# A change to a kernel

A Trainium2 kernel in raw Bass. Each change is traced through the code before it is run; then its result is given, and at the end why.

## The inputs

The reference program's inputs, by name, type and shape:

~~~text
L0_attn_x: float32 [4, 1024, 512]
L0_attn_Wq: float32 [512, 512]
L0_attn_Wk: float32 [512, 512]
L0_attn_Wv: float32 [512, 512]
L0_attn_Wo: float32 [512, 512]
L0_ffn_gate_cp: float32 [8134]
L0_ffn_up_cp: float32 [8134]
L0_ffn_down_cp: float32 [8134]
~~~

## The kernel

This version passes the check below. Parts that the changes do not touch are left out, as marked.

~~~python
from contextlib import ExitStack
import concourse.bass as bass
from concourse import mybir
ALU = mybir.AluOpType
ACT = mybir.ActivationFunctionType
AX = mybir.AxisListType
F32 = mybir.dt.float32
F32R = mybir.dt.float32r
F16 = mybir.dt.float16
P = 128
EPS = 1e-5
BANK = 512
WINDOW = 8
FEATURES = 8 + WINDOW
XN_SCALE = 2.0 ** 11
FEATURE_SCALE = 2.0 ** 8
MOMENT_SCALE = 2.0 ** -6
BOX = 40
CELLS = 16
Z_SCALE = 2.0 ** 7
# ... lines 21 to 25 left out
def held(engine, value):
    return value if isinstance(value, int) else engine.snap(value)
def attention_block(nc, x, wq, wk, wvT, wo, x1, raw_ctrl, unit_ctrl, unit_coef, job_in, s_dram, d_dram,
                    c_gate, c_up, c_out, features, feats, ffn_in, ident16):
    B, S, E = x.shape
    K = E // P
# ... lines 32 to 36 left out
    GATE, UP, DOWN, MOMENT = range(4)
    KF = unit_coef.shape[1] // 2
    UCOLS = unit_coef.shape[3]
    UNIT_STEPS = 9
    JOBS, JCOLS = job_in.shape[0] // B, job_in.shape[4]
# ... lines 42 to 44 left out
    with ExitStack() as ctx:
        def sb(name, shape, dt):
            return ctx.enter_context(nc.sbuf_tensor(name, shape, dt))
        def psum(name, shape, dt):
            return ctx.enter_context(nc.psum_tensor(name, shape, dt))
        def sem(name):
            return ctx.enter_context(nc.semaphore(name))
# ... lines 52 to 70 left out
        sums = sb("sums", [P, JOBS, JCOLS], F32)
        job_out = sb("job_out", [P, JOBS, 2, JCOLS], F16)
        units = sb("units", [P, 2, 5, UCOLS], F32)
# ... lines 74 to 82 left out
        stats = sb("stats", [P, 2, 6], F32)
# ... lines 84 to 96 left out
        ybank = psum("ybank", [P, 2, BANK], F32)
        tbank = psum("tbank", [P, 2, BANK], F32)
# ... lines 99 to 149 left out
        z_banks = [ybank[:, 1, :], ybank[:, 0, :]]
# ... lines 151 to 370 left out
        def _(act):
# ... lines 372 to 391 left out
            def body(b, more):
# ... lines 393 to 424 left out
                for t in range(NT):
# ... lines 426 to 428 left out
                    act.activation(y_n[:, t % 2, :], ybank[:, t % 2, :], ACT.Copy,
                                   scale=yr[:, t, 1:2]).then_inc(y_normed, 1)
# ... lines 431 to 448 left out
        def _(dve):
# ... lines 450 to 478 left out
            def mirror_lo(b, m):
                dve.wait_ge(tb_done, b * TB + m + 1)
                dve.tensor_copy(ga_lo[:, m + 1:K, m * P:(m + 1) * P],
                                tbank[:, 1, 0:(K - 1 - m) * P].rearrange("p (c n) -> p c n", n=P)).then_inc(tb_lo, 1)
            def job_lo(b, k):
                dve.wait_ge(job_hi_done, b * JOBS + k + 1)
                scale = DOWN if k < 4 else MOMENT
                dve.scalar_tensor_tensor(out=job_out[:, k, 1], in0=sums[:, k], scalar=wscale[:, scale:scale + 1],
                                         in1=job_out[:, k, 0], op0=ALU.mult, op1=ALU.subtract).then_inc(job_ready, 1)
# ... lines 488 to 492 left out
            def body(b, more):
                for m in range(K):
                    evac_lo(b, 1, m, tu_hi, tu_lo, 0, 1.0)
                    dve.wait_ge(tb_done, b * TB + K + m)
                    dve.tensor_copy(xT_lo[:, m, :], tbank[:, 1, :].bitcast(F16)).then_inc(tb_lo, 1)
# ... lines 498 to 503 left out
                for m in range(K + 1):
# ... lines 505 to 508 left out
                    if m >= 1:
# ... lines 510 to 513 left out
                        dve.tensor_scalar(ga_hi[:, m - 1, :], e, srec[:, m - 1:m], None,
                                          ALU.mult).then_inc(a_hi_done, 1)
# ... lines 516 to 535 left out
                for t in range(NT + 1):
                    if t < NT:
                        n = held(dve, b * NT + t + 1)
                        dve.wait_ge(y_done, n)
                        dve.bn_stats(ystats[:, t % 2, :], ybank[:, t % 2, :]).then_inc(y_bn, 1)
# ... lines 541 to 566 left out
            def scales():
# ... lines 568 to 575 left out
                dve.tensor_scalar(c_gate[:], expo[:, GATE:GATE + 1], power_of_two(-12) / Z_SCALE, None,
                                  ALU.mult).then_inc(scale_step, 1)
                dve.tensor_tensor(c_gu[:], expo[:, GATE:GATE + 1], expo[:, UP:UP + 1], ALU.mult).then_inc(scale_step, 1)
                dve.wait_ge(scale_step, 5)
                dve.tensor_scalar(wscale[:, GATE:UP + 1], rexpo[:, GATE:UP + 1], power_of_two(12), None,
                                  ALU.mult).then_inc(scale_step, 1)
                dve.tensor_scalar(wscale[:, DOWN:DOWN + 1], rexpo[:, DOWN:DOWN + 1], power_of_two(7), None,
                                  ALU.mult).then_inc(scale_step, 1)
                dve.tensor_scalar(wscale[:, MOMENT:MOMENT + 1], rexpo[:, DOWN:DOWN + 1], power_of_two(13), None,
                                  ALU.mult).then_inc(scale_step, 1)
                dve.tensor_scalar(c_up[:], rexpo[:, GATE:GATE + 1], power_of_two(-17) / Z_SCALE, None,
                                  ALU.mult).then_inc(scale_step, 1)
                dve.tensor_scalar(c_out[:], c_gu[:], expo[:, DOWN:DOWN + 1], power_of_two(-2),
                                  ALU.mult, ALU.mult).then_inc(scale_step, 1)
# ... lines 590 to 605 left out
        def _(pe):
            def product(out, l_hi, l_lo, r_hi, r_lo, start, stop):
                pe.matmul(out, l_hi, r_hi, start=start, stop=False)
                pe.matmul(out, l_hi, r_lo, start=False, stop=False)
                return pe.matmul(out, l_lo, r_hi, start=False, stop=stop)
            def mirror(b, m):
# ... lines 612 to 615 left out
                for part, src in ((0, ga_hi), (1, ga_lo)):
                    for c in range(m + 1, K):
                        mm = pe.transpose(tbank[:, part, (c - m - 1) * P:(c - m) * P],
                                          f32(src[:, m, c * P:(c + 1) * P]), ident32[:])
                mm.then_inc(tb_done, 1)
            def gram(b, m):
                for t in range(NT):
# ... lines 623 to 625 left out
                    mm = product(chain[:, m, 0:E - m * P], xn_hi[:, t, c], xn_lo[:, t, c],
                                 xn_hi[:, t, m * P:E], xn_lo[:, t, m * P:E], t == 0, t == NT - 1)
                mm.then_inc(chain_done, 1)
            def first_gram():
                for t in range(NT):
                    pe.wait_ge(xn_ready, t + 1)
                    for m in range(K):
                        c = slice(m * P, (m + 1) * P)
                        mm = product(chain[:, m, 0:E - m * P], xn_hi[:, t, c], xn_lo[:, t, c],
                                     xn_hi[:, t, m * P:E], xn_lo[:, t, m * P:E], t == 0, t == NT - 1)
                        if t == NT - 1:
                            mm.then_inc(chain_done, 1)
# ... lines 638 to 644 left out
            def square(m, hi, lo, r_hi, r_lo, ready):
                for k in range(K):
# ... lines 647 to 649 left out
                    mm = product(chain[:, m, :], hi(k)[:, c], lo(k)[:, c], r_hi(k), r_lo(k), k == 0, k == K - 1)
                mm.then_inc(chain_done, 1)
# ... lines 652 to 655 left out
            def token_features(m, tile):
# ... lines 657 to 660 left out
            def body(b, more):
                for m in range(K):
# ... lines 663 to 672 left out
                    for part, src in ((0, xn_hi), (1, xn_lo)):
                        for t in range(NT):
                            mm = pe.transpose(tbank[:, part, :].bitcast(F16)[:, t * P:(t + 1) * P],
                                              src[:, t, m * P:(m + 1) * P], ident16[:])
                    mm.then_inc(tb_done, 1)
# ... lines 678 to 693 left out
                if not more:
                    pe.wait_ge(feats.z_ready, XR)
                for t in range(NT):
# ... lines 697 to 699 left out
                    for k in range(K):
                        if t == 0:
                            pe.wait_ge(lo_done, b * EVACS + 3 * K + k + 1)
                        mm = product(ybank[:, t % 2, :], xT_hi[:, k, c], xT_lo[:, k, c], m_hi[:, k, :],
                                     m_lo[:, k, :], k == 0, k == K - 1)
                    mm.then_inc(y_done, 1)
# ... lines 706 to 717 left out
class TokenFeatures:
    def __init__(self, ctx, nc, K, tiles, spilled):
        def sb(name, shape, dt):
            return ctx.enter_context(nc.sbuf_tensor(name, shape, dt))
        def sem(name):
            return ctx.enter_context(nc.semaphore(name))
        E = K * P
        self.K, self.Q, self.spilled = K, 4, spilled
# ... lines 726 to 751 left out
        self.h_ready = sem("h_ready")
        self.hT_done = sem("hT_done")
        self.hT_copied = sem("hT_copied")
# ... lines 755 to 760 stand in the diff
    def spill(self, sp, first, last, g, buf=0):
        if first == 0:
# ... lines 763 to 769 stand in the diff
        pool.memset(self.heps[:], EPS).then_inc(self.const_ready, 1)
        pool.wait_ge(self.const_ready, 2)
    def scale(self, pool, m):
        n = held(pool, m + 1)
        pool.wait_ge(self.h_mv, n)
        pool.tensor_tensor(self.hr[:, 0:1], self.hmv[:, 1:2], self.heps[:], ALU.add).then_inc(self.h_eps, 1)
        pool.wait_ge(self.h_eps, n)
        pool.tensor_tensor(self.hr[:, 1:2], self.hr[:, 0:1], self.hmhalf[:], ALU.pow).then_inc(self.h_rstd, 1)
    def high(self, act, m):
        act.wait_ge(self.h_normed, m + 1)
# ... lines 780 to 791 stand in the diff
                           scale=Z_SCALE / (XN_SCALE * FEATURE_SCALE)).then_inc(self.z_hi_done, 1)
    def stats(self, dve, m, slot, count):
        n = held(dve, m + 1)
        dve.wait_ge(self.ln_loaded[slot], count * 16)
        dve.bn_stats(self.hstats[:], self.x_ln[:, slot, :]).then_inc(self.h_bn, 1)
        dve.wait_ge(self.h_bn, n)
        dve.memset(self.hcarrier[:], 0.0)
        dve.bn_aggr(self.hmv[:], self.hstats[:]).then_inc(self.h_mv, 1)
    def norm(self, dve, m, slot):
        dve.wait_ge(self.h_rstd, m + 1)
        dve.tensor_scalar(self.xn[:, 0, :], self.x_ln[:, slot, :], self.hmv[:, 0:1], self.hr[:, 1:2],
                          ALU.subtract, ALU.mult).then_inc(self.h_normed, 1)
    def low(self, dve, m):
        dve.wait_ge(self.h_hi_done, m + 1)
        dve.scalar_tensor_tensor(out=self.h_lo[:], in0=self.xn[:, 0, :], scalar=XN_SCALE, in1=self.h_hi[:],
                                 op0=ALU.mult, op1=ALU.subtract).then_inc(self.h_ready, 1)
# ... lines 808 to 824 stand in the diff
            pe.wait_ge(self.z_ready, m)
        view = banks[1].bitcast(F16)
        for part, src in ((0, self.h_hi), (1, self.h_lo)):
            for k in range(self.K):
# ... lines 829 to 838 stand in the diff
                pe.matmul(out, feat[:, 0, k, cols], hT[:, 0, k, :], start=True, stop=False)
                pe.matmul(out, feat[:, 0, k, cols], hT[:, 1, k, :], start=False, stop=False)
                mm = pe.matmul(out, feat[:, 1, k, cols], hT[:, 0, k, :], start=False, stop=True)
            mm.then_inc(self.z_done, 1)
class FfnInputs:
    def __init__(self, ctx, nc, K, tiles):
        def sb(name, shape, dt):
            return ctx.enter_context(nc.sbuf_tensor(name, shape, dt))
        def sem(name):
            return ctx.enter_context(nc.semaphore(name))
        E = K * P
        self.half, self.tiles = tiles // 2, tiles
        self.s_twice = sb("s_twice", [P, 2, self.half, 2, P], F16)
        self.s_low = sb("s_low", [P, 2, self.half, 2, P], F16)
# ... lines 853 to 857 left out
        self.z_loaded = [[sem(f"z_loaded{p}{h}") for h in range(2)] for p in range(2)]
    def weights_under(self, K, E):
        T, down = self.tiles, self.down
# ... lines 861 to 866 left out
    def load_units(self, sp, s_dram, rows):
        for side in range(2):
            sp.dma_start(self.s_twice[0:rows, side], s_dram[0, side]).then_inc(self.s_loaded, 16)
            sp.dma_start(self.s_twice[rows:2 * rows, side], s_dram[0, side]).then_inc(self.s_loaded, 16)
            sp.dma_start(self.s_low[0:rows, side], s_dram[1, side]).then_inc(self.s_loaded, 16)
            sp.dma_start(self.s_low[rows:2 * rows, side], s_dram[1, side]).then_inc(self.s_loaded, 16)
# ... lines 873 to 880 stand in the diff
    TOK = 512
    Q = TOK // P
    GROUPS = N // TOK
    I = ffn_in.tiles
    HALF = I // 2
    KF = K * FEATURES
    STEPS = GROUPS * I
    GATE, UP = range(2)
    RING = 4
    AHEAD = 6
    INTERS = 4
# ... lines 892 to 897 left out
    with ExitStack() as ctx:
        def sb(name, shape, dt):
            return ctx.enter_context(nc.sbuf_tensor(name, shape, dt))
        def psum(name, shape, dt):
            return ctx.enter_context(nc.psum_tensor(name, shape, dt))
        def sem(name):
            return ctx.enter_context(nc.semaphore(name))
        x_res = sb("x_res2", [P, 2, E], F32)
        s_twice, s_low, z_loaded = ffn_in.s_twice, ffn_in.s_low, ffn_in.z_loaded
        z = [ffn_in.z0, ffn_in.z1]
        hidden = [sb(f"act{n}", [P, I, 2 * TOK], F16) for n in range(2)]
# ... lines 909 to 914 left out
        gated = sb("gated", [P, 2, TOK], F32)
        inter = sb("inter", [P, INTERS, TOK], F32)
        mom_hi = sb("mom_hi", [P, 2, TOK], F16)
        mom_lo = sb("mom_lo", [P, 2, TOK], F16)
        y = sb("y", [P, 2, E], F32)
        ostats = sb("ostats", [P, 2, 6], F32)
# ... lines 921 to 930 stand in the diff
        up_done = sem("up_done")
        silu_done = sem("silu_done")
        inter_done = sem("inter_done")
        inter_hi_done = sem("inter_hi_done")
        inter_ready = sem("inter_ready")
        mom_done = sem("mom_done")
# ... lines 937 to 939 left out
        y_act = sem("y_act")
        y_dve = sem("y_dve")
# ... lines 942 to 944 left out
        o_rstd = sem("o_rstd")
        o_mr = sem("o_mr")
        o_normed = sem("o_normed")
# ... lines 948 to 963 stand in the diff
                    back = 1 + (at + after) // I
                    if not isinstance(g, int) or g >= back:
                        yield g - back, q
        @block.sync
        def _(sp):
            def load_res(g, q):
                sp.dma_start(x_res[:, q % 2, :], x1_t[g * Q + q]).then_inc(res2_loaded[q], 16)
            def finish(g, q):
                sp.wait_ge(out_ready, held(sp, g * Q + q + 1))
                sp.dma_start(out_t[g * Q + q], x_res[:, q % 2, :]).then_inc(out_stored[q], 16)
            def reload(g, q):
                sp.wait_ge(out_stored[q], held(sp, g * 16 + 16))
                if q < 2:
                    load_res(g, q + 2)
                else:
# ... lines 979 to 988 stand in the diff
                    feats.load(sp, x1_t, m, (ahead + AHEAD + 2) % RING)
                if j == 2 and not (isinstance(g, int) and g == GROUPS - 1):
                    regroup(g + 1, 1 - par, count)
                for i in range(4 * j, 4 * j + 4):
                    for before, q in outputs(g, i, 2):
                        finish(before, q)
                        reload(before, q)
# ... lines 996 to 1000 left out
            for b in range(I // PER):
                sp.dma_start(w_box[:, b * PER:(b + 1) * PER], d_dram[b][:, 0:PER]).then_inc(ffn_in.down_loaded, 16)
                for c in range(2):
                    bank, quarter = (2 * b + c) // 4, (2 * b + c) % 4
# ... lines 1005 to 1013 left out
            for q in range(Q):
                sp.wait_ge(out_stored[q], GROUPS * 16)
        @block.gpsimd
        def _(pool):
            def low(n, i, par):
                pool.wait_ge(inter_hi_done, held(pool, n + 1))
                pool.tensor_tensor(hidden[par][:, i, TOK:2 * TOK], inter[:, i % INTERS, :], hidden[par][:, i, 0:TOK],
                                   ALU.subtract).then_inc(inter_ready, 1)
            def o_scale(g, q):
                n = held(pool, g * Q + q + 1)
                pool.wait_ge(o_mv, n)
                pool.tensor_tensor(orr[:, q, 0:1], omv[:, q, 1:2], feats.heps[:], ALU.add).then_inc(o_eps, 1)
                pool.wait_ge(o_eps, n)
# ... lines 1027 to 1047 stand in the diff
            for q in range(Q):
                o_scale(GROUPS - 1, q)
        @block.scalar
        def _(act):
            def high(g, n, i, par):
                act.wait_ge(inter_done, n + 1)
                act.wait_ge(part_done, g * PARTS + (13 + i // 4))
# ... lines 1055 to 1061 stand in the diff
                act.activation(mom_hi[:, bank, :], mbank[bank][:], ACT.Copy, scale=MOMENT_SCALE).then_inc(mom_hi_done, 1)
            def y_out(g, q):
# ... lines 1064 to 1102 stand in the diff
            o_norm(GROUPS - 2, Q - 1)
            for q in range(Q):
                if q % 2 == 0:
                    y_out(GROUPS - 1, q)
                if q:
                    o_norm(GROUPS - 1, q - 1)
            o_norm(GROUPS - 1, Q - 1)
        @block.vector
        def _(dve):
            def product(n, i):
                dve.wait_ge(silu_done, n + 1)
# ... lines 1114 to 1120 stand in the diff
                dve.scalar_tensor_tensor(out=mom_lo[:, bank, :], in0=mbank[bank][:], scalar=MOMENT_SCALE,
                                         in1=mom_hi[:, bank, :], op0=ALU.mult, op1=ALU.subtract).then_inc(mom_ready, 1)
            def y_out(g, q):
# ... lines 1124 to 1130 stand in the diff
                dve.bn_stats(ostats[:, q % 2, :], y[:, q % 2, :]).then_inc(o_bn, 1)
                dve.wait_ge(o_bn, n)
                dve.memset(carrier2[:], 0.0)
                dve.bn_aggr(omv[:, q, :], ostats[:, q % 2, :]).then_inc(o_mv, 1)
            def o_finish(g, q):
                n = held(dve, g * Q + q + 1)
                dve.wait_ge(res2_loaded[q], held(dve, g * 16 + 16))
                dve.wait_ge(o_mr, n)
# ... lines 1139 to 1172 stand in the diff
            product(0, 0)
            product(1, 1)
            feats.turn_copy(dve, Q + 1, z_banks)
            feats.stats(dve, Q + 2, 2, 2)
            feats.z_low(dve, Q + 1, 1, z_banks)
# ... lines 1178 to 1182 left out
            for q in range(Q):
                if q % 2 == 1:
                    y_out(GROUPS - 1, q)
                o_stats(GROUPS - 1, q)
                if q:
                    o_finish(GROUPS - 1, q - 1)
            o_finish(GROUPS - 1, Q - 1)
        @block.tensor
# ... lines 1191 to 1207 stand in the diff
                pe.wait_ge(inter_ready, g * I + (2 * p + 2))
                if p < 2 and not (isinstance(g, int) and g == 0):
                    pe.wait_ge(mom_ready, g * 2 + p - 1)
                bank = mbank[p % 2]
                for part in range(2):
                    for col in range(4):
                        r, half = 2 * p + col // 2, col % 2
                        mm = pe.matmul(bank[32 * col:32 * col + 32], basis[:, r, 32 * half:32 * half + 32],
                                       hidden[par][:, r, part * TOK:(part + 1) * TOK],
                                       start=p < 2 and part == 0, stop=p >= I // 2 - 2 and part == 1)
                if p >= I // 2 - 2:
                    mm.then_inc(mom_done, 1)
# ... lines 1220 to 1234 stand in the diff
                    pe.matmul(out, hidden[par][:, r, high], box[:, 0], start=False, stop=False)
                    pe.matmul(out, hidden[par][:, r, high], box[:, 1], start=False, stop=False)
                    mm = pe.matmul(out, hidden[par][:, r, low], box[:, 0], start=False, stop=False)
                return mm
            def part(g, number, par):
                if isinstance(g, int) and g == 0 and number == 0:
                    pe.wait_ge(ffn_in.down_loaded, 12 * 16)
# ... lines 1242 to 1276 stand in the diff
                part(GROUPS - 1, number, 1)
def piece_grid(n_ctrl, n_samples, r):
    import numpy as np
# ... lines 1280 to 1285 left out
def piece_powers(step, r, seg, later):
# ... lines 1287 to 1289 left out
    half = P // 2
# ... lines 1291 to 1295 left out
    return np.concatenate(np.split(a, parts, axis=-1), axis=0)
def phase_order(n_ctrl, n_samples, K):
    import numpy as np
    step = (n_ctrl - 1.0) / (n_samples - 1)
    units = n_samples // (K * P)
# ... lines 1301 to 1303 left out
def column_order(n_ctrl, n_samples, hidden, shift=17):
# ... lines 1305 to 1313 left out
def box_units(order, cols, base, n_ctrl, n_samples):
    import numpy as np
    inner = order.size
    at = np.arange(cols.size) % P
    rel = (segments(inner * cols[:, None] + np.arange(inner), n_ctrl, n_samples) - base[cols][:, None])
    fits, cell = np.ones((4, inner), bool), np.zeros((4, inner), np.int64)
    for j in range(4):
        before, after = rel[at < box_low(j)], rel[at >= box_low(j) + BOX]
# ... lines 1322 to 1344 left out
    units = np.zeros((inner // P, P), np.int64)
# ... lines 1346 to 1363 left out
def moment_table(units, cell, cells, centre):
# ... lines 1365 to 1372 left out
    half = table.astype(np.float16)
    assert (half == table).all()
    return half.transpose(1, 0, 2)
def down_jobs(units, cols, base, cells, centre, n_ctrl, n_samples, batches):
# ... lines 1377 to 1390 left out
    at = np.arange(cols.size) % P
    m_points = np.zeros((2, P, 4, cols.size), np.int64)
    m_coef = np.zeros((2, P, 4, cols.size), np.float64)
    for j in range(4):
        low = box_low(j)
# ... lines 1396 to 1409 left out
        return np.concatenate([p for b in range(batches) for p in (w[b * per:b * per + per], m[2 * b:2 * b + 2])])
    return pieces(points, m_points), pieces(coef, m_coef).astype(np.float32)
def feature_tables(units, cols_of_x, K, n_ctrl, n_samples):
    import numpy as np
    order = units.ravel()
    T = order.size // P
# ... lines 1416 to 1419 left out
    for k in range(K):
# ... lines 1421 to 1425 left out
        for t in range(T):
            cols = ((t // 4 * 4 + np.arange(4)[:, None]) * P + 32 * (t % 4) + np.arange(32)).ravel()
            kinds, kind, count = np.unique(later[:, cols], axis=0, return_inverse=True, return_counts=True)
# ... lines 1429 to 1445 left out
    for k in range(K):
        feat[:, k] = feat[cols_of_x[k * P:(k + 1) * P] - k * P, k]
    feat *= FEATURE_SCALE
# ... lines 1449 to 1455 stand in the diff
    hidden = x.shape[2]
    x1 = nc.dram_tensor("x1", out.shape, F32, kind="Internal").ap()
    s_dram = nc.dram_tensor("unit_features", (2, 2, kf, unit_coef.shape[0], 2, unit_coef.shape[3]), F16,
# ... lines 1459 to 1465 stand in the diff
                               for name in ("c_gate", "c_up", "c_out")]
        feats = TokenFeatures(ctx, nc, hidden // P, tiles, z_spill)
        ffn_in = FfnInputs(ctx, nc, hidden // P, tiles)
        id16 = ctx.enter_context(nc.sbuf_tensor("ident16", [P, P], F16))
# ... lines 1470 to 1472 left out
def kernel(**inputs):
# ... lines 1474 to 1478 left out
    def dram(name, a):
        arrays[name] = np.ascontiguousarray(a)
        return nc.dram_tensor(name, arrays[name].shape, mybir.dt.from_np(arrays[name].dtype), kind="ExternalInput").ap()
    x = np.asarray(inputs["L0_attn_x"])
    hidden = x.shape[-1]
    cps = [np.asarray(inputs[f"L0_ffn_{n}_cp"]) for n in ("gate", "up", "down")]
    n_ctrl = cps[0].shape[0]
    ffn = 4 * hidden
    K, I = hidden // P, ffn // P
    order = phase_order(n_ctrl, ffn * hidden, K)
# ... lines 1489 to 1494 stand in the diff
    def chunks(a, n):
        return np.stack(np.split(a, n, axis=-1))
    args = [
        dram("x", x[:, :, cols]), dram("wq", np.asarray(inputs["L0_attn_Wq"])[cols]),
        dram("wk", np.asarray(inputs["L0_attn_Wk"])[cols]), dram("wvT", np.asarray(inputs["L0_attn_Wv"])[cols].T),
# ... lines 1500 to 1512 left out
~~~

## The check

Each version is built for the chip and then run in the instruction-level simulator with its race detector on. The run must end, and the outputs must be finite and agree with the reference within bounds. A version can fail by a data race, a semaphore race, a deadlock, NaN or inf, wrong values, a read of memory that it has not written, or a refusal by the build. The simulator fills memory that was never written with NaN and refuses most reads of bytes that still belong to an earlier tile.

## Change 1, to the kernel above

~~~diff
--- before.py
+++ after.py
@@ -755,6 +755,7 @@
         self.z_done = sem("z_done")
         self.z_hi_done = sem("z_hi_done")
         self.z_ready = sem("z_ready")
+        self.z_half_ready = sem("z_half_ready")
         self.z_spilled = [sem(f"z_spilled{h}") for h in range(2)]
     def load(self, sp, x1_t, m, slot):
         sp.dma_start(self.x_ln[:, slot, :], x1_t[m]).then_inc(self.ln_loaded[slot], 16)
@@ -763,7 +764,7 @@
             sp.wait_ge(self.z_ready, (g + 1) * self.Q)
         for n in range(first, last):
             half, k, part = n // (2 * self.K), n // 2 % self.K, n % 2
-            sp.dma_start(self.spilled[half, part, k].rearrange("f t n -> t f n"),
+            sp.dma_start(self.spilled[half, k, :, :, part].rearrange("f t n -> t f n"),
                          self.z_parts[buf][part][:, half * self.K + k, :]).then_inc(self.z_spilled[half], 16)
     def constants(self, pool):
         pool.memset(self.hmhalf[:], -0.5).then_inc(self.const_ready, 1)
@@ -780,12 +781,12 @@
         if not (isinstance(m, int) and m == 0):
             act.wait_ge(self.hT_done, m)
         act.activation(self.h_hi[:], self.xn[:, 0, :], ACT.Copy, scale=XN_SCALE).then_inc(self.h_hi_done, 1)
-    def z_high(self, act, m, q, groups_before, banks, buf=0):
+    def z_high(self, act, m, q, groups_before, banks, buf=0, halves=(0, 1)):
         K = self.K
-        if q == 0 and not (isinstance(groups_before, int) and groups_before == 0):
+        if halves[0] == 0 and q == 0 and not (isinstance(groups_before, int) and groups_before == 0):
             for half in range(2):
                 act.wait_ge(self.z_spilled[half], groups_before * self.SPILLS // 2 * 16)
-        for half in range(2):
+        for half in halves:
             act.wait_ge(self.z_done, m * 2 + half + 1)
             act.activation(self.z_parts[buf][0][:, half * K:(half + 1) * K, q * P:(q + 1) * P],
                            banks[half].rearrange("p (k n) -> p k n", n=P), ACT.Copy,
@@ -808,17 +809,17 @@
     def turn_copy(self, dve, m, banks):
         dve.wait_ge(self.hT_done, m + 1)
         dve.tensor_copy(self.hT[:].rearrange("p a k n -> p (a k n)"), banks[1].bitcast(F16)).then_inc(self.hT_copied, 1)
-    def z_low(self, dve, m, q, banks, buf=0):
+    def z_low(self, dve, m, q, banks, buf=0, halves=(0, 1)):
         K = self.K
         high, low_t = self.z_parts[buf]
-        for half in range(2):
+        for half in halves:
             dve.wait_ge(self.z_hi_done, m * 2 + half + 1)
             low = dve.scalar_tensor_tensor(out=low_t[:, half * K:(half + 1) * K, q * P:(q + 1) * P],
                                            in0=banks[half].rearrange("p (k n) -> p k n", n=P),
                                            scalar=Z_SCALE / (XN_SCALE * FEATURE_SCALE),
                                            in1=high[:, half * K:(half + 1) * K, q * P:(q + 1) * P],
                                            op0=ALU.mult, op1=ALU.subtract)
-        low.then_inc(self.z_ready, 1)
+            low.then_inc((self.z_half_ready, self.z_ready)[half], 1)
     def turn(self, pe, m, banks, ident):
         pe.wait_ge(self.h_ready, m + 1)
         if not (isinstance(m, int) and m == 0):
@@ -829,10 +830,13 @@
                 mm = pe.transpose(view[:, (part * self.K + k) * P:(part * self.K + k + 1) * P],
                                   src[:, k * P:(k + 1) * P], ident[:])
         mm.then_inc(self.hT_done, 1)
-    def products(self, pe, m, banks):
+    def products(self, pe, m, banks, halves=(0, 1)):
         feat, hT = self.feat, self.hT
-        pe.wait_ge(self.hT_copied, m + 1)
-        for half in range(2):
+        for half in halves:
+            if half == 0:
+                pe.wait_ge(self.hT_copied, m + 1)
+            elif halves == (1,):
+                pe.wait_ge(self.z_half_ready, m + 1)
             cols = slice(half * self.ZCOLS, (half + 1) * self.ZCOLS)
             for k in range(self.K):
                 out = banks[half][:, k * P:(k + 1) * P]
@@ -873,8 +877,11 @@
     def load_z(self, sp, feats, g, par, half):
         z = self.z0 if par == 0 else self.z1
         sp.wait_ge(feats.z_spilled[half], (g + 1) * feats.SPILLS // 2 * 16)
-        sp.dma_start(z[:, half * self.half:(half + 1) * self.half, :],
-                     feats.spilled[half].rearrange("a k f t n -> (a k f) t n")).then_inc(self.z_loaded[par][half], 16)
+        pairs = self.half // 2
+        for two in range(2):
+            sp.dma_start(z[64 * two:64 * two + 64, half * self.half:(half + 1) * self.half, :],
+                         feats.spilled[half][:, :, two * pairs:(two + 1) * pairs].rearrange("k f t a n -> (k f) (t a) n")
+                         ).then_inc(self.z_loaded[par][half], 16)
 def ffn_block(nc, x1, feats, ffn_in, d_dram, moments, c_gate, c_up, c_out, out, id16):
     N, E = x1.shape
     K = E // P
@@ -921,10 +928,14 @@
         omv = sb("omv", [P, Q, 2], F32)
         orr = sb("orr", [P, Q, 3], F32)
         carrier2 = sb("carrier2", [P, 1], F32)
-        gbank, ubank, tbank, zbank = [psum(n, [P, BANK], F32) for n in ("gbank", "ubank", "turned", "zbank")]
-        ybank = [psum(f"ybank{q}", [P, BANK], F32) for q in range(2)]
+        gbanks = [psum(f"gbank{e}", [P, BANK], F32) for e in range(2)]
+        ubanks = [psum(f"ubank{e}", [P, BANK], F32) for e in range(2)]
+        zbank, ybank = [psum(n, [P, BANK], F32) for n in ("zbank", "ybank")]
         mbank = [psum(f"mbank{q}", [P, BANK], F32) for q in range(2)]
-        z_banks = [zbank[:], tbank[:]]
+        z_banks = [zbank[:], zbank[:]]
+        last_outputs = [ybank, gbanks[0], ubanks[0], gbanks[1]]
+        def out_bank(g, q):
+            return last_outputs[q] if isinstance(g, int) and g == GROUPS - 1 else ybank
         res2_loaded = [sem(f"res2_loaded{q}") for q in range(Q)]
         out_stored = [sem(f"out_stored{q}") for q in range(Q)]
         gate_done = sem("gate_done")
@@ -948,16 +959,16 @@
         out_ready = sem("out_ready")
         block = ctx.enter_context(nc.Block())
         def schedule(engine, quad):
-            def group(g, par, count, made, begun, more):
+            def group(g, par, count, made, begun, more, owed):
                 for j in range(Q):
-                    quad(g, par, count, j, j < made, j < begun, more)
-            group(0, 0, 1, Q, Q, True)
-            group(1, 1, 1, Q, Q, True)
+                    quad(g, par, count, j, j < made, j < begun, more, j - 1 < made if j else owed)
+            group(0, 0, 1, Q, Q, True, False)
+            group(1, 1, 1, Q, Q, True, True)
             with engine.Fori(0, GROUPS // 2 - 2) as pair:
                 for par in range(2):
-                    group(2 * pair + (2 + par), par, pair + 2, Q, Q, True)
-            group(GROUPS - 2, 0, GROUPS // 2, 2, 1, False)
-            group(GROUPS - 1, 1, GROUPS // 2, 0, 0, False)
+                    group(2 * pair + (2 + par), par, pair + 2, Q, Q, True, True)
+            group(GROUPS - 2, 0, GROUPS // 2, 2, 1, False, True)
+            group(GROUPS - 1, 1, GROUPS // 2, 0, 0, False, False)
         def outputs(g, i, after):
             for at, q in EVAC_AT.items():
                 if (at + after) % I == i:
@@ -979,10 +990,10 @@
                     load_res(g + 1, q - 2)
             def regroup(g, par, loads_before):
                 for half in range(2):
-                    sp.wait_ge(z_loaded[1 - par][half], loads_before * 16)
+                    sp.wait_ge(z_loaded[1 - par][half], loads_before * 32)
                     feats.spill(sp, half * feats.SPILLS // 2, (half + 1) * feats.SPILLS // 2, g, 1 - par)
                     ffn_in.load_z(sp, feats, g, par, half)
-            def quad(g, par, count, j, made, begun, more):
+            def quad(g, par, count, j, made, begun, more, owed):
                 for ahead in ((0,), (1,), (2, 3), ())[j] if more else ():
                     m = g * Q + ahead + AHEAD + 2
                     sp.wait_ge(feats.h_normed, m - RING + 1)
@@ -1027,21 +1038,23 @@
                 pool.tensor_tensor(orr[:, q, 1:2], orr[:, q, 0:1], feats.hmhalf[:], ALU.pow).then_inc(o_rstd, 1)
                 pool.wait_ge(o_rstd, n)
                 pool.tensor_tensor(orr[:, q, 2:3], omv[:, q, 0:1], orr[:, q, 1:2], ALU.mult).then_inc(o_mr, 1)
-            def quad(g, par, count, j, made, begun, more):
-                for s in range(4):
-                    i = 4 * j + s
-                    n = g * I + i
-                    if not (isinstance(n, int) and n == STEPS - 1):
-                        low(n + 1, (i + 1) % I, par if i + 1 < I else 1 - par)
-                    for before, q in outputs(g, i, 1):
-                        o_scale(before, q)
-                    if s == 1 and begun:
-                        feats.scale(pool, g * Q + j + AHEAD + 1)
+            def low_pair(g, i, par):
+                for e in range(2):
+                    low(g * I + (i + 2 + e), (i + 2 + e) % I, par if i + 2 < I else 1 - par)
+            def quad(g, par, count, j, made, begun, more, owed):
+                low_pair(g, 4 * j, par)
+                if begun:
+                    feats.scale(pool, g * Q + j + AHEAD + 1)
+                for before, q in outputs(g, 4 * j, 0):
+                    o_scale(before, q)
+                if not (isinstance(g, int) and g == GROUPS - 1 and j == Q - 1):
+                    low_pair(g, 4 * j + 2, par)
             pool.sem_inc(part_done, 2 * PARTS)
             pool.sem_inc(y_act, 1)
             pool.sem_inc(y_dve, 1)
             feats.scale(pool, Q + 1)
             low(0, 0, 0)
+            low(1, 1, 0)
             feats.scale(pool, Q + 2)
             schedule(pool, quad)
             o_scale(GROUPS - 2, Q - 1)
@@ -1055,7 +1068,9 @@
                 act.copy(hidden[par][:, i, 0:TOK], inter[:, i % INTERS, :]).then_inc(inter_hi_done, 1)
             def silu_at(n, slot):
                 act.wait_ge(gate_done, n + 1)
-                act.activation(gated[:, slot % 2, :], gbank[:], ACT.Silu, scale=c_gate[:]).then_inc(silu_done, 1)
+                if not (isinstance(n, int) and n < 2):
+                    act.wait_ge(inter_done, n - 1)
+                act.activation(gated[:, slot % 2, :], gbanks[slot % 2][:], ACT.Silu, scale=c_gate[:]).then_inc(silu_done, 1)
             def moment_hi(g, bank):
                 act.wait_ge(mom_done, g * 2 + (bank + 1))
                 act.wait_ge(part_done, g * PARTS + (PARTS + (13, 16)[bank]))
@@ -1064,39 +1079,48 @@
                 act.wait_ge(part_done, held(act, g * PARTS + (2 * PARTS + 4 * q + 4)))
                 if not (isinstance(g, int) and g == 0 and q < 2):
                     act.wait_ge(out_ready, held(act, g * Q + (q - 1)))
-                act.activation(y[:, q % 2, :], ybank[0][:], ACT.Copy, scale=c_out[:]).then_inc(y_act, 1)
+                act.activation(y[:, q % 2, :], out_bank(g, q)[:], ACT.Copy, scale=c_out[:]).then_inc(y_act, 1)
             def o_norm(g, q):
                 act.wait_ge(o_rstd, held(act, g * Q + q + 1))
                 act.activation(y[:, q % 2, :], y[:, q % 2, :], ACT.Copy, scale=orr[:, q, 1:2]).then_inc(o_normed, 1)
-            def quad(g, par, count, j, made, begun, more):
-                for s in range(4):
-                    i = 4 * j + s
-                    n = g * I + i
-                    last = isinstance(n, int) and n >= STEPS - 2
-                    if not (last and n == STEPS - 1):
-                        if i + 1 < I:
-                            high(g, n + 1, i + 1, par)
-                        else:
-                            high(g + 1, n + 1, 0, 1 - par)
-                    if not last:
-                        silu_at(n + 2, (s + 2) % 4)
-                    for before, q in outputs(g, i, 0):
-                        if q % 2 == 0:
-                            y_out(before, q)
-                    for before, q in outputs(g, i, 2):
-                        o_norm(before, q)
-                    if i == 0 and not (isinstance(g, int) and g == 0):
-                        moment_hi(g - 1, 1)
-                    if i == I - 1:
-                        moment_hi(g, 0)
-                    if s == 0 and made:
-                        feats.high(act, g * Q + j + AHEAD)
-                    if s == 3 and made:
-                        feats.z_high(act, g * Q + j + AHEAD, (j + 2) % Q, g + 1, z_banks, par if j < 2 else 1 - par)
+            def silu_pair(g, i):
+                for e in range(2):
+                    silu_at(g * I + (i + 2 + e), i + 2 + e)
+            def high_pair(g, i, par):
+                for e in range(2):
+                    if i + 2 < I:
+                        high(g, g * I + (i + 2 + e), i + 2 + e, par)
+                    else:
+                        high(g + 1, g * I + (i + 2 + e), e, 1 - par)
+            def quad(g, par, count, j, made, begun, more, owed):
+                i, m = 4 * j, g * Q + j + AHEAD
+                for before, q in outputs(g, i, 0):
+                    if q % 2 == 0:
+                        y_out(before, q)
+                silu_pair(g, i)
+                if owed:
+                    feats.z_high(act, m - 1, (j + 1) % Q, g + 1, z_banks, 1 - par if j == 3 else par, (1,))
+                if made:
+                    feats.high(act, m)
+                high_pair(g, i, par)
+                if i == 0 and not (isinstance(g, int) and g == 0):
+                    moment_hi(g - 1, 1)
+                last = isinstance(g, int) and g == GROUPS - 1 and j == Q - 1
+                if not last:
+                    silu_pair(g, i + 2)
+                if made:
+                    feats.z_high(act, m, (j + 2) % Q, g + 1, z_banks, par if j < 2 else 1 - par, (0,))
+                for before, q in outputs(g, i + 2, 2):
+                    o_norm(before, q)
+                if not last:
+                    high_pair(g, i + 2, par)
+                if j == Q - 1:
+                    moment_hi(g, 0)
             silu_at(0, 0)
+            silu_at(1, 1)
             feats.high(act, Q + 1)
             high(0, 0, 0, 0)
-            silu_at(1, 1)
+            high(0, 1, 1, 0)
             feats.z_high(act, Q + 1, 1, 1, z_banks)
             schedule(act, quad)
             moment_hi(GROUPS - 1, 1)
@@ -1114,7 +1138,7 @@
                 dve.wait_ge(up_done, n + 1)
                 if not (isinstance(n, int) and n < INTERS):
                     dve.wait_ge(inter_ready, n - INTERS + 1)
-                dve.scalar_tensor_tensor(out=inter[:, i % INTERS, :], in0=ubank[:], scalar=c_up[:],
+                dve.scalar_tensor_tensor(out=inter[:, i % INTERS, :], in0=ubanks[i % 2][:], scalar=c_up[:],
                                          in1=gated[:, i % 2, :], op0=ALU.mult, op1=ALU.mult).then_inc(inter_done, 1)
             def moment_lo(g, bank):
                 dve.wait_ge(mom_hi_done, g * 2 + (bank + 1))
@@ -1124,7 +1148,7 @@
                 dve.wait_ge(part_done, held(dve, g * PARTS + (2 * PARTS + 4 * q + 4)))
                 if not (isinstance(g, int) and g == 0 and q < 2):
                     dve.wait_ge(out_ready, held(dve, g * Q + (q - 1)))
-                dve.tensor_scalar(y[:, q % 2, :], ybank[1][:], c_out[:], None, ALU.mult).then_inc(y_dve, 1)
+                dve.tensor_scalar(y[:, q % 2, :], out_bank(g, q)[:], c_out[:], None, ALU.mult).then_inc(y_dve, 1)
             def o_stats(g, q):
                 n = held(dve, g * Q + q + 1)
                 dve.wait_ge((y_act, y_dve)[q % 2], held(dve, g * 2 + (q // 2 + 2)))
@@ -1139,34 +1163,38 @@
                 dve.wait_ge(o_normed, n)
                 dve.scalar_tensor_tensor(out=x_res[:, q % 2, :], in0=y[:, q % 2, :], scalar=orr[:, q, 2:3],
                                          in1=x_res[:, q % 2, :], op0=ALU.subtract, op1=ALU.add).then_inc(out_ready, 1)
-            def quad(g, par, count, j, made, begun, more):
-                m = g * Q + j + AHEAD
+            def product_pair(g, i):
+                for e in range(2):
+                    product(g * I + (i + 2 + e), i + 2 + e)
+            def quad(g, par, count, j, made, begun, more, owed):
+                i, m = 4 * j, g * Q + j + AHEAD
                 loads = g + (1 + (j + AHEAD + 1) // RING)
-                for s in range(4):
-                    i = 4 * j + s
-                    n = g * I + i
-                    if s == 2 and made:
-                        feats.turn_copy(dve, m, z_banks)
-                    if not (isinstance(n, int) and n >= STEPS - 2):
-                        product(n + 2, i + 2)
-                    if i == 0 and not (isinstance(g, int) and g == 0):
-                        moment_lo(g - 1, 1)
-                    if i == I - 1:
-                        moment_lo(g, 0)
-                    for before, q in outputs(g, i, 0):
-                        if q % 2 == 1:
-                            y_out(before, q)
-                    for before, q in outputs(g, i, 1):
-                        o_stats(before, q)
-                    for before, q in outputs(g, i, 2):
-                        o_finish(before, q)
-                    if s == 0 and made:
-                        feats.norm(dve, m, (j + AHEAD) % RING)
-                        feats.low(dve, m)
-                    if s == 1 and begun:
-                        feats.stats(dve, m + 1, (j + AHEAD + 1) % RING, loads)
-                    if s == 3 and made:
-                        feats.z_low(dve, m, (j + 2) % Q, z_banks, par if j < 2 else 1 - par)
+                for before, q in outputs(g, i, 0):
+                    if q % 2 == 1:
+                        y_out(before, q)
+                if made:
+                    feats.norm(dve, m, (j + AHEAD) % RING)
+                product_pair(g, i)
+                if owed:
+                    feats.z_low(dve, m - 1, (j + 1) % Q, z_banks, 1 - par if j == 3 else par, (1,))
+                if made:
+                    feats.low(dve, m)
+                if begun:
+                    feats.stats(dve, m + 1, (j + AHEAD + 1) % RING, loads)
+                for before, q in outputs(g, i, 0):
+                    o_stats(before, q)
+                if i == 0 and not (isinstance(g, int) and g == 0):
+                    moment_lo(g - 1, 1)
+                if made:
+                    feats.turn_copy(dve, m, z_banks)
+                if not (isinstance(g, int) and g == GROUPS - 1 and j == Q - 1):
+                    product_pair(g, i + 2)
+                if made:
+                    feats.z_low(dve, m, (j + 2) % Q, z_banks, par if j < 2 else 1 - par, (0,))
+                for before, q in outputs(g, i + 2, 2):
+                    o_finish(before, q)
+                if j == Q - 1:
+                    moment_lo(g, 0)
             feats.stats(dve, Q + 1, 1, 2)
             feats.norm(dve, Q + 1, 1)
             feats.low(dve, Q + 1)
@@ -1191,17 +1219,20 @@
         def _(pe):
             def gate_up(n, i, par, count):
                 if i % HALF == 0:
-                    pe.wait_ge(z_loaded[par][i // HALF], count * 16)
-                side, c = i // HALF, i % HALF
-                for w, bank, free, done in ((GATE, gbank, silu_done, gate_done), (UP, ubank, inter_done, up_done)):
-                    if not (isinstance(n, int) and n == 0):
+                    pe.wait_ge(z_loaded[par][i // HALF], count * 32)
+                side, first = i // HALF, isinstance(n, int) and n == 0
+                for w, banks, free, done in ((GATE, gbanks, silu_done, gate_done), (UP, ubanks, inter_done, up_done)):
+                    if not first:
                         pe.wait_ge(free, n)
-                    for part, start in ((s_twice, True), (s_low, False)):
+                    for part, low, start, stop in ((s_twice, 0, True, False), (s_twice, 1, False, False),
+                                                   (s_low, 0, False, True)):
                         for u in range(4):
-                            rows = slice(32 * u, 32 * u + 32)
-                            mm = pe.matmul(bank[rows], part[:, side, c, w, rows], z[par][:, i // 4 * 4 + u, :],
-                                           start=start, stop=not start)
-                    mm.then_inc(done, 1)
+                            for e in range(2):
+                                rows, at = slice(64 * (u % 2), 64 * (u % 2) + 64), 32 * (u ^ e)
+                                mm = pe.matmul(banks[e][at:at + 32],
+                                               part[rows, side, (i + e) % HALF, w, 32 * u:32 * u + 32],
+                                               z[par][rows, i // 4 * 4 + u // 2 * 2 + low, :], start=start, stop=stop)
+                    mm.then_inc(done, 2)
             def moment_pair(g, p, par):
                 if isinstance(g, int) and g == 0 and p == 0:
                     pe.wait_ge(basis_loaded, 16)
@@ -1220,15 +1251,18 @@
             def moment_rows(g, q, bank):
                 if q == 0:
                     pe.wait_ge(mom_ready, g * 2 + (bank + 1))
-                if bank == 0:
-                    pe.wait_ge((y_act, y_dve)[q % 2], held(pe, g * 2 + (q // 2 + 1)))
-                tokens, sums = slice(q * P, (q + 1) * P), ybank[q % 2][:]
+                if bank == 0 and out_bank(g, q) is ybank:
+                    pe.wait_ge((y_dve, y_act)[q % 2], held(pe, g * 2 + ((q + 1) // 2 + 1)))
+                elif bank == 0 and q == 1:
+                    pe.wait_ge(silu_done, STEPS)
+                    pe.wait_ge(inter_done, STEPS)
+                tokens, sums = slice(q * P, (q + 1) * P), out_bank(g, q)[:]
                 pe.matmul(sums, mom_hi[:, bank, tokens], w_mom[:, bank, 0, :], start=bank == 0, stop=False)
                 pe.matmul(sums, mom_hi[:, bank, tokens], w_mom[:, bank, 1, :], start=False, stop=False)
                 return pe.matmul(sums, mom_lo[:, bank, tokens], w_mom[:, bank, 0, :], start=False, stop=bank == 1)
-            def boxes_of(q, rows, par):
+            def boxes_of(bank, q, rows, par):
                 high, low = slice(q * P, (q + 1) * P), slice(TOK + q * P, TOK + (q + 1) * P)
-                view = ybank[q % 2][:].rearrange("p (k n) -> p k n", k=K)
+                view = bank[:].rearrange("p (k n) -> p k n", k=K)
                 for r in rows:
                     out = view[:, :, box_low(r % 4):box_low(r % 4) + BOX]
                     box = w_box[:, r].rearrange("p a (k n) -> p a k n", k=K)
@@ -1242,35 +1276,38 @@
                 q, n = number // 4, number % 4
                 if n == 0:
                     moment_rows(g, q, 0)
-                mm = boxes_of(q, range(4 * n, 4 * n + 4), par)
+                mm = boxes_of(out_bank(g, q), q, range(4 * n, 4 * n + 4), par)
                 if n == 3:
                     mm = moment_rows(g, q, 1)
                 mm.then_inc(part_done, 1)
-            def quad(g, par, count, j, made, begun, more):
+            def quad(g, par, count, j, made, begun, more, owed):
                 m = g * Q + j + AHEAD
                 first = isinstance(g, int) and g == 0
-                for s in range(4):
-                    i = 4 * j + s
+                for i in (4 * j, 4 * j + 2):
                     n = g * I + i
                     if i + 2 < I:
                         gate_up(n + 2, i + 2, par, count)
                     elif not (isinstance(n, int) and n >= STEPS - 2):
-                        gate_up(n + 2, i + 2 - I, 1 - par, count + par)
+                        gate_up(n + 2, 0, 1 - par, count + par)
+                    if i == 4 * j and owed:
+                        feats.products(pe, m - 1, z_banks, (1,))
                     if i == 0 and not first:
                         moment_pair(g - 1, I // 2 - 1, 1 - par)
-                    elif i % 2 == 0 and i:
+                    elif i:
                         moment_pair(g, i // 2 - 1, par)
                     if not first:
                         part(g - 1, i, 1 - par)
-                    if s == 1 and made:
+                    if i == 4 * j + 2 and made:
+                        feats.products(pe, m, z_banks, (0,))
+                    if not first:
+                        part(g - 1, i + 1, 1 - par)
+                    if i == 4 * j and made:
                         feats.turn(pe, m, z_banks, id16)
-                    if s == 2 and made:
-                        feats.products(pe, m, z_banks)
             pe.wait_ge(ffn_in.s_loaded, 8 * 16)
             gate_up(0, 0, 0, 1)
-            gate_up(1, 1, 0, 1)
             feats.turn(pe, Q + 1, z_banks, id16)
-            feats.products(pe, Q + 1, z_banks)
+            feats.products(pe, Q + 1, z_banks, (0,))
+            feats.products(pe, Q + 1, z_banks, (1,))
             schedule(pe, quad)
             moment_pair(GROUPS - 1, I // 2 - 1, 1)
             for number in range(PARTS):
@@ -1449,7 +1486,8 @@
     high = feat.astype(np.float16)
     low = (feat - high).astype(np.float16)
     assert (high.astype(np.float64) + low == feat).all()
-    features = np.stack([high, low], 1).reshape(P, 2, K, T * FEATURES)
+    halves = [t.reshape(P, K, 2, T // 4, 2, FEATURES).swapaxes(3, 4) for t in (high, low)]
+    features = np.stack(halves, 1).reshape(P, 2, K, T * FEATURES)
     return features, points.reshape(K * FEATURES, 5, -1), coef.reshape(K * FEATURES, 5, -1).astype(np.float32)
 def build(nc, x, wq, wk, wvT, wo, raw_ctrl, unit_ctrl, unit_coef, job_in, moments, features, out):
     tiles, kf = moments.shape[1], unit_coef.shape[1] // 2
@@ -1459,7 +1497,7 @@
                             kind="Internal").ap()
     d_dram = nc.dram_tensor("down_jobs", (x.shape[0], P, job_in.shape[0] // x.shape[0], 2, job_in.shape[4]), F16,
                             kind="Internal").ap()
-    z_spill = nc.dram_tensor("token_features", (2, 2, hidden // P, FEATURES, tiles // 2, 512), F16,
+    z_spill = nc.dram_tensor("token_features", (2, hidden // P, FEATURES, tiles // 2, 2, 512), F16,
                              kind="Internal").ap()
     with ExitStack() as ctx:
         c_gate, c_up, c_out = [ctx.enter_context(nc.sbuf_tensor(name, [P, 1], F32))
@@ -1489,6 +1527,7 @@
     cols, base = column_order(n_ctrl, ffn * hidden, hidden)
     units, cell, cells, centre = box_units(order, cols, base, n_ctrl, ffn * hidden)
     features, unit_points, unit_coef = feature_tables(units, cols, K, n_ctrl, ffn * hidden)
+    units[1::2] = units[1::2].reshape(-1, 4, 32)[:, [1, 0, 3, 2]].reshape(-1, P)
     job_points, job_coef = down_jobs(units, cols, base, cells, centre, n_ctrl, ffn * hidden, x.shape[0])
     every = np.minimum(np.arange(-(-n_ctrl // P) * P), n_ctrl - 1).reshape(P, -1)
     B = x.shape[0]
~~~

### Trace

1. Hunks in order.
 - TokenFeatures: new semaphore `z_half_ready`. The spill target becomes `spilled[half, k, :, :, part]`. `z_high`, `z_low` and `products` take `halves`.
 - `load_z`: two DMAs of 64 partitions each, in a new row layout.
 - ffn PSUM: `gbanks` x2, `ubanks` x2, one `zbank`, one `ybank`. `z_banks` names one bank twice. `last_outputs` is added.
 - `schedule` passes `owed`. `z_loaded` waits use 32.
 - Pool, ACT, DVE and PE quads work in pairs. `silu_at` gains a wait on `inter_done`.
 - `gate_up`: 64-row matmuls, increment 2. `moment_rows` and `boxes_of` take `out_bank`.
 - Host: feature halves swapped, `z_spill` shape, `units[1::2]` permuted.

2. PSUM space: 2+2+1+1+2 banks of 512 fp32 make eight, which is exactly the eight banks the Trainium skill gives (PSUM). It fits.

3. Does the z layout agree end to end? With T=16, `reshape(P, K, 2, T // 4, 2, FEATURES).swapaxes(3, 4)` sends tile t=2a+b of a half to position 4b+a. `load_z` puts positions 4·two..4·two+3 on partitions 64·two, at z index 2·(position−4·two)+part. `gate_up` reads partitions 64·(u%2), index `i // 4 * 4 + u // 2 * 2 + low`. For i=4, u=3, low=1 that is partitions 64.., index 7, so a=3, b=1, t=7. The old index was 4+3=7. For i=8 (half 1), u=0, low=0: index 8, t=8. Both agree. The slice over t leaves k and f mergeable (k stride = 16 f strides) and (t a) contiguous.

4. Products: `(s_twice, 0)`, `(s_twice, 1)`, `(s_low, 0)` are hi·hi, hi·lo, lo·hi. `load_units` copies both tables to rows 0..63 and 64..127, so odd u finds its coefficients. Only lo·lo is lost, the same term the other products omit.

5. Does the accumulation break? Bank e, quadrant u^e is started once, by the first part, and gets the same u in all three parts. Each bank × quadrant therefore has one row tile: bank 0 quadrant 1 is always u=1 (rows 64..127), bank 1 quadrant 1 is always u=0. The Trainium skill (PSUM) measured the row-tile collision in one bank × quadrant. It also quotes a vendor warning that is stricter, about different row tiles on one bank at once. Here bank 0 does see rows 0..63 in quadrant 0 and rows 64..127 in quadrant 1. Whether the check applies the strict form is not settled by the code; it stays a risk.

6. In odd tiles output block b holds u=b^1. `units[1::2]...[:, [1, 0, 3, 2]]` permutes the same blocks after `feature_tables` and before `down_jobs`. The `moment_table` call is left out.

7. `mm.then_inc(done, 2)`: gate_up(0) brings `gate_done` to 2, and silu 0 and 1 wait for 1 and 2. The last matmul is e=1. The Trainium skill says matmuls complete in program order, so bank 0 is finished too. PE's next pair waits `free >= n`: pair 2 needs `silu_done` 2 and `inter_done` 2, so all four banks have been read.

8. Is `gated` overwritten early? silu n waits `inter_done >= n-1`, hence product n−2 is finished. For n=2 it waits 1. It closes.

9. Shared zbank. turn(m) waits `z_ready >= m`, now raised only by half 1. `products(m,(0,))` waits `hT_copied`. `products(m,(1,))` waits `z_half_ready >= m+1`, raised by `z_low` half 0 after ACT's read, through `z_hi_done`. turn_copy(m+1) waits `hT_done`, issued behind products(m,(1,)) on PE, so hT is not overwritten early. In the prologue, products half 1 of token 5 waits `z_half_ready` 6; DVE's default `z_low` raises it before waiting for half 1. The attention phase keeps two banks, both halves and no half wait.

10. `owed`: group 0 starts False, since token Q+1=5 is complete. Middle groups use True. Group GROUPS−2 with made=2 gives True for j=0,1,2 and False at j=3. The last group has none. The buffer `1 - par if j == 3 else par` and q=(j+1)%Q match the previous quad's, and at j=3 the spill wait was already met by half 0.

11. Can a middle quad stall? Let n=gI+4j.
 - PE: gate_up n+2, products(m−1,1), moment pair, two parts, turn(m), gate_up n+4, moment pair, part, products(m,0), part.
 - ACT: y_out, silu n+2/n+3, z_high(m−1,1), high(m), high n+2/n+3, silu n+4/n+5, z_high(m,0), o_norm, high n+4/n+5.
 - DVE: y_out, norm, products n+2/n+3, z_low(m−1,1), low, stats, o_stats, turn_copy, products n+4/n+5, z_low(m,0), o_finish.
 - Pool: two lows, scale, o_scale, two lows.
 gate_up n+4 needs product n+3, which precedes turn_copy. Product n+5 needs `inter_ready >= n+2`, and the previous quad's lows reached n+1. turn needs low(m), earlier on DVE. o_norm needs o_scale, which Pool reaches after scale(m+1). No cycle appears.

12. SP at j=2 waits `z_ready >= (g+2)*4`, token 4g+7. Its half 1 is now produced early in j=2 and needs no load from after that regroup. PE wants the new z only at i=14. Two increments of 16 give 32 per load in `regroup` and `gate_up` alike, and only full counts are waited for.

13. One ybank: q=0 waits `y_dve >= 2g+1` (q=3 of the previous group, with the initial 1), q=1 `y_act >= 2g+2`, q=2 `y_dve >= 2g+2`, q=3 `y_act >= 2g+3`. Each is the preceding evacuation. `EVAC_AT` is left out; the new quads need its keys to be multiples of four. The remaining `o_scale(GROUPS - 2, Q - 1)` and `o_norm(GROUPS - 2, Q - 1)` tails are consistent with q=3 at 16. DVE's tail lines are left out.

14. Final group: q=1,2,3 use gbanks[0], ubanks[0], gbanks[1]. `silu_done` and `inter_done >= STEPS` precede them, and the readers use the same `out_bank`.

15. hidden and mom reuse: `high(g+1,0)` at the end of j=3 waits `(g+1)*16+13`, part 12 of group g−1, which PE issues at i=12. `moment_hi(g,0)` wants p=6, issued at i=14, and the same part 12. Both are reachable.

16. The name "ybank" is also given to a PSUM tensor in `attention_block`. That block's stack closes with its function; whether the builder objects to a repeated name is not shown. The old name "turned" for `tbank` raises some doubt, but no printed line refuses the repeat.

17. Weighing: no certain fault was met. The riskiest new access is PE's half-1 product into the single `zbank` while half 0 is being evacuated; `pe.wait_ge(self.z_half_ready, m + 1)` closes it. Residual risks are the repeated name, the row tiles sharing a bank, and the unseen `EVAC_AT`. The version is expected to pass.

Verdict before the run: it passes the check (chance of passing: 68 in 100).

### Result

The version was refused by the build.

~~~text
ValueError: Tensor name 'ybank' already used (TensorDebugInfo(tensor_name='ybank', format='NHC', shape=VecI64([128, 2, 512])))
  line 1547, in kernel: build(nc, *args, out)
  line 1510, in build: ffn_block(nc, x1, feats, ffn_in, d_dram, moments, c_gate, c_up, c_out, out, id16)
  line 933, in ffn_block: zbank, ybank = [psum(n, [P, BANK], F32) for n in ("zbank", "ybank")]
  line 909, in psum: return ctx.enter_context(nc.psum_tensor(name, shape, dt))
~~~

## Trying a fix

Step 16 of the trace already named this fault. The message's `ybank` of shape [128, 2, 512] is `attention_block`'s tensor, and the line marked 933 asks for the name again; closing the earlier stack frees no name.

~~~diff
--- before.py
+++ after.py
@@ -931,5 +931,5 @@
         gbanks = [psum(f"gbank{e}", [P, BANK], F32) for e in range(2)]
         ubanks = [psum(f"ubank{e}", [P, BANK], F32) for e in range(2)]
-        zbank, ybank = [psum(n, [P, BANK], F32) for n in ("zbank", "ybank")]
+        zbank, ybank = [psum(n, [P, BANK], F32) for n in ("zbank", "out_bank")]
         mbank = [psum(f"mbank{q}", [P, BANK], F32) for q in range(2)]
         z_banks = [zbank[:], zbank[:]]
~~~

The tensor name becomes `out_bank`, which no printed tensor or semaphore bears, while the Python variable stays `ybank`, so every use keeps its bank. The space stays at eight banks. The refusal came before any of the new waits and matmuls was run, so a second fault may show: row tiles that share a bank, the unseen `EVAC_AT`, or a wait in the paired schedule. Those risks weigh more than the rename. Chance of passing: 77 in 100.

The patched version passed the check.

The run confirms that the repeated name was the only fault the check finds, and that change 1's waits and matmuls pass as written. The patch cures the fault for the check and gives up nothing: no order, bank or overlap changes. It was not run on a chip, and the row tiles that share a bank in step 5 are not settled for one. No other printed name needs mending.

## Why change 1 failed

A tensor name given as here, to `nc.sbuf_tensor` or `nc.psum_tensor`, may be used once on one `nc`, even across functions whose `ExitStack` has closed. The rule comes from the refusal, and the passing rename bears it out. Before the change, `psum(f"ybank{q}", [P, BANK], F32)` kept the feed-forward names apart from the attention block's, and its `tbank` was named "turned". Eight banks fit, so space was not the reason.

On a chip. The build refuses this version, so no program exists and nothing reaches a chip.

The trace in hindsight. Step 16 reached the right line and then let it go: "whether the builder objects to a repeated name is not shown", "no printed line refuses the repeat".

The printed code gave strong hints. `ffn_block` named its own tensors "x_res2" and "ybank0"/"ybank1", and the removed line bound the variable `tbank` to the name "turned" although the attention block already had "tbank". That last spelling is best explained by names having to be unique across both functions. The step noticed it and gave it too little weight. Step 17 then listed the repeated name among residual risks and still forecast a pass.

Step 2 checked only that eight banks fit, which is correct but covers one of the two things an allocation needs.

The semaphore counts in steps 7 to 13 hold on recount. The first build ended before any of them could run. The patched version differs from change 1 in one name string alone, so its pass tests those waits as written and agrees with the steps.

To carry over. When a change adds or renames a tensor in one of several functions that share one `nc`, compare the name string, not the Python variable, with every tensor name allocated earlier, including those whose `ExitStack` has closed. An odd spelling such as "turned" for `tbank` is evidence that names must be unique.
